# A change to a kernel

A Trainium2 kernel in Tile for eight cores. Each change is traced through the code before it is run; then its result is given, and at the end why.

## The inputs

From the reference program:

~~~python
kernel_name = 'mk_flamingo_gated_d1_seqx_r8_244991'
~~~

The reference program's inputs, by name, type and shape, before any split over the cores:

~~~text
x: bfloat16 [2, 512, 128]
ctx_768: bfloat16 [2, 154, 96]
g_xattn: bfloat16 [1]
g_ffn: bfloat16 [1]
L0_xattn_Wq: bfloat16 [128, 128]
L0_xattn_bq: bfloat16 [128]
L0_xattn_Wk: bfloat16 [96, 128]
L0_xattn_bk: bfloat16 [128]
L0_xattn_Wv: bfloat16 [96, 128]
L0_xattn_bv: bfloat16 [128]
L0_xattn_Wo: bfloat16 [128, 128]
L0_xattn_bo: bfloat16 [128]
L0_ffn_gate_w: bfloat16 [128, 8]
L0_ffn_w1: bfloat16 [8, 128, 512]
L0_ffn_b1: bfloat16 [8, 512]
L0_ffn_w2: bfloat16 [8, 512, 128]
L0_ffn_b2: bfloat16 [8, 128]
~~~

## The kernel

This version passes the check below.

~~~python
from concourse import mybir
BF = mybir.dt.bfloat16
F16 = mybir.dt.float16
F32 = mybir.dt.float32
AF = mybir.ActivationFunctionType
OP = mybir.AluOpType
AX = mybir.AxisListType
ET = mybir.EngineType
def input_shard_spec():
    return {
        "x": ("core_a", ("core_b", "hbm"), None),
        "ctx_768": ("core_a", None, None),
    }
def kernel(tc, ins, outs):
    nc = tc.nc
    out = outs[0]
    pe, dve, act, pool, sp = nc.tensor, nc.vector, nc.scalar, nc.gpsimd, nc.sync
    with tc.sbuf_pool(name="sb", bufs=1) as sb, tc.psum_pool(name="ps", bufs=1) as ps:
        def S(shape, dt, name):
            return sb.tile(shape, dt, name=name)
        def P(shape, dt, name, bank):
            return ps.tile(shape, dt, name=name, offset=bank * 2048)
        ident = S([128, 128], BF, "ident")
        onesb = S([128, 128], BF, "onesb")
        cmat = S([128, 128], BF, "cmat")
        x_s = S([128, 128], BF, "x_s")
        c_s = S([77, 192], BF, "c_s")
        wk = S([97, 128], BF, "wk")
        wv = S([97, 128], BF, "wv")
        wq = S([128, 128], BF, "wq")
        wo = S([128, 128], BF, "wo")
        bq = S([128, 128], BF, "bq")
        tie = S([128, 8], BF, "tie")
        bo = S([128, 1], BF, "bo")
        gw = S([128, 8], BF, "gw")
        g2 = S([128, 2], BF, "g2")
        w1 = S([128, 8, 512], BF, "w1")
        w2 = S([128, 8, 4, 128], BF, "w2")
        b1z = S([128, 512], BF, "b1z")
        b2z = S([128, 128], BF, "b2z")
        eps = S([128, 1], F32, "eps")
        cT = S([97, 256], BF, "cT")
        Vm = S([128, 4, 160], F16, "Vm")
        Vr = S([128, 4, 32], F16, "Vr")
        OM = S([128, 160], F16, "OM")
        OR = S([128, 32], F16, "OR")
        ohP = S([128, 4, 32], F16, "ohP")
        mask = S([128, 4], F32, "mask")
        mr = S([128, 4], F32, "mr")
        mrd = S([128, 32], F32, "mrd")
        mh = S([128, 16], F32, "mh")
        w1_d = ins["L0_ffn_w1"].rearrange("e d h -> d e h")
        w2_d = ins["L0_ffn_w2"].rearrange("e (p c) d -> p e (c d)", c=4)
        Km = [S([128, 128], F16, f"Km{j}") for j in range(4)]
        Pm = [S([128, 4, 128], BF, f"Pm{j}") for j in range(5)]
        sc = float(8 ** -0.5)
        M = S([128, 264], F16, "M")
        KR = S([128, 16, 32], F16, "KR")
        with tc.manual_schedule(engines={ET.PE, ET.Activation, ET.DVE, ET.Pool, ET.SP}):
            act.preload_act_table_set("natural_log_exp_and_others")
            dve.memset(onesb[:], 1.0)
            dve.memset(bq[:], 0.0)
            sp.dma_start(out=x_s[:], in_=ins["x"][0, :, :])
            sp.dma_start(out=wq[:], in_=ins["L0_xattn_Wq"][:, :])
            sp.dma_start(out=c_s[:], in_=ins["ctx_768"][0, :, :].rearrange("(p t) d -> p (t d)", t=2))
            sp.dma_start(out=wk[0:96, :], in_=ins["L0_xattn_Wk"][:, :])
            sp.dma_start(out=wk[96:97, :], in_=ins["L0_xattn_bk"][:].unsqueeze(0))
            sp.dma_start(out=g2[:, 0:1], in_=ins["g_xattn"][:].unsqueeze(0).to_broadcast([128, 1]))
            sp.dma_start(out=g2[:, 1:2], in_=ins["g_ffn"][:].unsqueeze(0).to_broadcast([128, 1]))
            sp.dma_start(out=wv[0:96, :], in_=ins["L0_xattn_Wv"][:, :])
            sp.dma_start(out=wo[:], in_=ins["L0_xattn_Wo"][:, :])
            pool.affine_select(ident[:], onesb[:], pattern=[[-1, 128]], compare_op=OP.is_equal, fill=0.0, base=0, channel_multiplier=1)
            pool.dma_start(out=bq[0:1, :], in_=ins["L0_xattn_bq"][:].unsqueeze(0))
            pool.dma_start(out=wv[96:97, :], in_=ins["L0_xattn_bv"][:].unsqueeze(0))
            pool.memset(b1z[:], -1e30)
            pool.dma_start(out=gw[:], in_=ins["L0_ffn_gate_w"][:, :])
            pool.dma_start(out=bo[:], in_=ins["L0_xattn_bo"][:].unsqueeze(1))
            for g in range(4):
                (sp, pool)[g % 2].dma_start(out=b1z[34 * g : 34 * g + 2, :], in_=ins["L0_ffn_b1"][2 * g : 2 * g + 2, :])
            pool.memset(OR[:], 0.0)
            for g in range(4):
                pool.memset(OR[32 * g : 32 * g + 26, 8 * g : 8 * g + 8], 1.0)
            for e in range(8):
                pool.memset(tie[:, e : e + 1], -e * 2.0**-31)
            pool.memset(b2z[:], 0.0)
            pool.dma_start(out=b2z[0:8, :], in_=ins["L0_ffn_b2"][:, :])
            pool.memset(ohP[:], 0.0)
            for i in range(2):
                e = slice(4 * i, 4 * i + 4)
                sp.dma_start(out=w1[:, e, :], in_=w1_d[:, e, :])
                sp.dma_start(out=w2[:, e, :, :].rearrange("p e c d -> p e (c d)"), in_=w2_d[:, e, :])
            dve.memset(eps[:], 1e-5)
            dve.memset(cT[:], 0.0)
            dve.memset(cT[96:97, 0:128], 1.0)
            dve.memset(cT[96:97, 128:256].rearrange("p (g k) -> p g k", g=4)[:, :, 0:26], 1.0)
            dve.memset(Vm[:], 0.0)
            dve.memset(OM[:], 0.0)
            dve.memset(OM[:].rearrange("p (j f) -> p j f", f=40)[:, :, 0:8], 1.0)
            dve.tensor_reduce(mask[:], ident[:].rearrange("p (q j d) -> p j q d", q=4, j=4), AX.XY, OP.add)
            dve.tensor_reduce(mh[:], ident[:].rearrange("p (h d) -> p h d", h=16), AX.X, OP.add)
            dve.tensor_reduce(mr[:], ident[:].rearrange("p (r k) -> p r k", r=4), AX.X, OP.add)
            dve.tensor_copy(mrd[:].rearrange("p (r d) -> p r d", r=4), mr[:].unsqueeze(2).to_broadcast([128, 4, 8]))
            act.activation(cmat[:], ident[:], AF.Copy, bias=-1.0 / 128)
            act.activation(M[:, 0:128], ident[:], AF.Copy, bias=-1.0 / 128)
            act.activation(M[:, 136:264], ident[:], AF.Copy)
            def dummy(k, t):
                for _ in range(k):
                    pe.matmul(t, lhsT=onesb[:], rhs=onesb[:])
            def dummy_cols(k, t):
                for _ in range(k):
                    for q in range(4):
                        pe.matmul(t[32 * q : 32 * q + 32, :], lhsT=onesb[:, 0:32], rhs=onesb[:], skip_group_check=True)
            p_R = P([128, 4, 128], F32, "p_R", 4)
            p_d = p_R[:, 0, :]
            dummy(16, p_d)
            p_xT = P([128, 128], BF, "p_xT", 0)
            pe.transpose(p_xT[:], x_s[:], ident[:])
            st1 = S([128, 6], F32, "st1")
            ag1 = S([128, 2], F32, "ag1")
            dve.bn_stats(st1[:], x_s[:])
            dve.bn_aggr(ag1[:], st1[:])
            xT = S([128, 128], BF, "xT")
            act.activation(xT[:], p_xT[:], AF.Copy)
            p_cs = P([128, 128], F32, "p_cs", 3)
            dummy(2, p_d)
            pe.matmul(p_cs[:], lhsT=onesb[:], rhs=wq[:])
            ln1 = S([128, 1], F32, "ln1")
            rs1 = S([128, 1], F32, "rs1")
            act.activation(ln1[:], ag1[:, 1:2], AF.Ln, bias=eps[:])
            csm = S([128, 128], F32, "csm")
            dve.tensor_tensor(csm[:], p_cs[:], ag1[:, 0:1].to_broadcast([128, 128]), OP.mult)
            act.activation(rs1[:], ln1[:], AF.Exp, scale=-0.5)
            p_XW = P([128, 128], F32, "p_XW", 2)
            dummy(1, p_d)
            pe.matmul(p_XW[:], lhsT=xT[:], rhs=wq[:])
            p_cT = P([96, 160], BF, "p_cT", 1)
            pe.transpose(p_cT[:, 0:77], c_s[:, 0:96], ident[0:77, 0:77])
            pe.transpose(p_cT[:, 80:157], c_s[:, 96:192], ident[0:77, 0:77])
            XW = S([128, 128], F16, "XW")
            dve.tensor_tensor(XW[:], p_XW[:], csm[:], OP.subtract)
            dg1 = S([128, 128], F16, "dg1")
            dve.tensor_scalar(dg1[:], ident[:], rs1[:], None, OP.mult)
            ga = S([128, 2], F32, "ga")
            gsn = S([128, 2], F32, "gsn")
            gt = S([128, 2], F32, "gt")
            ge = S([128, 2], F32, "ge")
            gd = S([128, 2], F32, "gd")
            gr = S([128, 2], F32, "gr")
            gn = S([128, 2], F32, "gn")
            cTv = p_cT[:].rearrange("p (t k) -> p t k", t=2)
            act.activation(cT[0:96, 0:128].rearrange("p (t k) -> p t k", t=2), cTv[:, :, 0:64], AF.Copy)
            act.activation(
                cT[0:96, 128:256].rearrange("p (g k) -> p g k", g=4)[:, :, 0:26].rearrange("p g (t k) -> p g t k", t=2),
                cTv[:, :, 64:77].unsqueeze(1).to_broadcast([96, 4, 2, 13]),
                AF.Copy,
            )
            p_Q = P([128, 128], F32, "p_Q", 5)
            p_K = P([128, 160], F32, "p_K", 7)
            p_V = P([128, 256], F32, "p_V", 6)
            dummy(5, p_d)
            pe.matmul(p_K[:, 0:128], lhsT=wk[:], rhs=cT[:, 0:128], skip_group_check=True)
            pe.matmul(p_K[:, 128:160], lhsT=wk[:], rhs=cT[:, 128:160], skip_group_check=True)
            pe.matmul(p_Q[:], lhsT=bq[:], rhs=onesb[:], start=True, stop=False)
            pe.matmul(p_Q[:], lhsT=XW[:], rhs=dg1[:], start=False, stop=True)
            QT = S([128, 128], F16, "QT")
            act.activation(QT[:], p_Q[:], AF.Copy)
            def keys(j):
                dve.scalar_tensor_tensor(Km[j][:], p_K[:, 0:128], 1.0, mask[:, j : j + 1].to_broadcast([128, 128]), OP.mult, OP.mult)
            keys(0)
            keys(1)
            dve.scalar_tensor_tensor(ga[:], g2[:], -1.0, g2[:], OP.mult, OP.max)
            dve.tensor_scalar(gsn[:], g2[:], 0.0, 2.0, OP.is_ge, OP.mult)
            act.activation(ge[:], ga[:], AF.Exp, scale=-2.0)
            p_S = P([128, 4, 512], F32, "p_S", 0)
            def scores(j0):
                for j in (j0, j0 + 1):
                    for q in range(4):
                        s = slice(32 * q, 32 * q + 32)
                        pe.matmul(p_S[:, q, 128 * j : 128 * j + 128], lhsT=Km[j][s, 0:128], rhs=QT[s, :])
            p_Z = P([128, 128], F32, "p_Z", 6)
            def exp(j):
                if j < 4:
                    act.activation(Pm[j][:], p_S[:, :, 128 * j : 128 * j + 128], AF.Exp, scale=sc)
                else:
                    act.activation(Pm[4][:], p_R[:], AF.Exp, scale=sc)
            def values(j):
                if j < 4:
                    kw = dict(start=j == 0, stop=j == 3, skip_group_check=True)
                    for q in range(4):
                        s = slice(32 * q, 32 * q + 32)
                        pe.matmul(p_Z[s, :], lhsT=OM[:, 32 * j : 32 * j + 32], rhs=Pm[j][:, q, :], **kw)
                    for q in range(4):
                        s = slice(32 * q, 32 * q + 32)
                        pe.matmul(p_O[s, :], lhsT=Vm[:, q, 32 * j : 32 * j + 32], rhs=Pm[j][:, q, :], **kw)
                else:
                    kw = dict(start=False, stop=False, skip_group_check=True)
                    for c in range(4):
                        s = slice(32 * c, 32 * c + 32)
                        pe.matmul(p_Z[s, :], lhsT=OR[:], rhs=Pm[4][:, c, :], **kw)
                    for c in range(4):
                        s = slice(32 * c, 32 * c + 32)
                        pe.matmul(p_O[s, :], lhsT=Vr[:, c, :], rhs=Pm[4][:, c, :], **kw)
            woT = S([128, 128], BF, "woT")
            WoM = S([128, 264], F16, "WoM")
            bog = S([128, 128], F16, "bog")
            Mlo = S([128, 8], BF, "Mlo")
            WoMlo = S([128, 8], BF, "WoMlo")
            dummy(3, p_d)
            scores(0)
            pe.matmul(p_V[:, 0:128], lhsT=cT[:, 0:128], rhs=wv[:], skip_group_check=True)
            pe.matmul(p_V[:, 128:256], lhsT=cT[:, 128:256], rhs=wv[:], skip_group_check=True)
            dummy(5, p_Q[:])
            exp(0)
            dve.scalar_tensor_tensor(
                KR[:],
                p_K[:, 128:160].unsqueeze(1).to_broadcast([128, 16, 32]),
                1.0,
                mh[:].unsqueeze(2).to_broadcast([128, 16, 32]),
                OP.mult,
                OP.mult,
            )
            keys(2)
            keys(3)
            dve.tensor_copy(
                Vm[:].rearrange("p q (j f) -> p q j f", f=40)[:, :, :, 0:8],
                p_V[:, 0:128].rearrange("p (q j d) -> p q j d", q=4, j=4),
            )
            dve.scalar_tensor_tensor(
                Vr[:],
                p_V[:, 128:256].rearrange("p (c f) -> p c f", c=4),
                1.0,
                mrd[:].unsqueeze(1).to_broadcast([128, 4, 32]),
                OP.mult,
                OP.mult,
            )
            for c in range(4):
                pe.matmul(p_R[:, c, :], lhsT=KR[:, 4 * c : 4 * c + 4, :], rhs=QT[:])
            exp(1)
            p_oT = P([128, 136], F32, "p_oT", 7)
            pe.matmul(p_oT[:, 0:128], lhsT=wo[:], rhs=ident[:], skip_group_check=True)
            pe.matmul(p_oT[:, 128:136], lhsT=cmat[:], rhs=gw[:], skip_group_check=True)
            dummy(5, p_Q[:])
            scores(2)
            p_O = P([128, 128], F32, "p_O", 5)
            values(0)
            exp(4)
            exp(2)
            dve.tensor_copy(woT[:], p_oT[:, 0:128])
            dve.tensor_scalar(M[:, 128:136], p_oT[:, 128:136], 0.5, None, OP.mult)
            dve.tensor_scalar(gd[:], ge[:], 1.0, None, OP.add)
            dve.tensor_scalar(gn[:], ge[:], -1.0, 1.0, OP.mult, OP.add)
            dve.scalar_tensor_tensor(Mlo[:], p_oT[:, 128:136], 0.5, M[:, 128:136], OP.mult, OP.subtract)
            dve.reciprocal(gr[:], gd[:])
            dve.scalar_tensor_tensor(gn[:], gsn[:], -1.0, gn[:], OP.add, OP.mult)
            dve.tensor_tensor(gt[:], gn[:], gr[:], OP.mult)
            dve.scalar_tensor_tensor(bog[:], bo[:].to_broadcast([128, 128]), 1.0, gt[:, 0:1].to_broadcast([128, 128]), OP.mult, OP.mult)
            values(1)
            values(4)
            p_wm = P([128, 264], F32, "p_wm", 7)
            pe.matmul(p_wm[:], lhsT=woT[:], rhs=M[:], start=True, stop=False, skip_group_check=True)
            pe.matmul(p_wm[:, 128:136], lhsT=woT[:], rhs=Mlo[:], start=False, stop=True, skip_group_check=True)
            dve.tensor_scalar(WoM[:], p_wm[:], gt[:, 0:1], None, OP.mult)
            dve.scalar_tensor_tensor(WoMlo[:], p_wm[:, 128:136], gt[:, 0:1], WoM[:, 128:136], OP.mult, OP.subtract)
            exp(3)
            values(2)
            dummy_cols(4, p_R[:, 0, :])
            values(3)
            p_C = P([128, 128], F32, "p_C", 7)
            p_X = P([128, 136], F32, "p_X", 4)
            kw = dict(start=False, stop=False, skip_group_check=True)
            for t, c in ((p_C, slice(0, 128)), (p_X, slice(128, 264))):
                pe.matmul(t[:], lhsT=xT[:], rhs=M[:, c], start=True, stop=False, skip_group_check=True)
                pe.matmul(t[:], lhsT=bog[:], rhs=M[:, c], **kw)
            pe.matmul(p_X[:, 0:8], lhsT=xT[:], rhs=Mlo[:], **kw)
            pe.matmul(p_X[:, 0:8], lhsT=onesb[:], rhs=tie[:], **kw)
            pe.matmul(p_X[:, 0:8], lhsT=bog[:], rhs=Mlo[:], **kw)
            p_CT = P([128, 128], F32, "p_CT", 0)
            pe.matmul(p_CT[:], lhsT=M[:, 0:128], rhs=xT[:], start=True, stop=False)
            pe.matmul(p_CT[:], lhsT=M[:, 0:128], rhs=bog[:], start=False, stop=False)
            p_h = [P([128, 4, 128], F32, f"p_h{i}", i) for i in range(1, 4)]
            p_d = p_h[2][:, 0, :]
            lnZ = S([128, 128], F32, "lnZ")
            rZ = S([128, 128], F32, "rZ")
            oT = S([128, 128], F16, "oT")
            act.activation(lnZ[:], p_Z[:], AF.Ln)
            act.activation(rZ[:], lnZ[:], AF.Exp, scale=-1.0)
            dve.tensor_tensor(oT[:], p_O[:], rZ[:], OP.mult)
            dummy(4, p_d)
            pe.matmul(p_C[:], lhsT=oT[:], rhs=WoM[:, 0:128], start=False, stop=True, skip_group_check=True)
            pe.matmul(p_X[:], lhsT=oT[:], rhs=WoM[:, 128:264], **kw)
            pe.matmul(p_X[:, 0:8], lhsT=oT[:], rhs=WoMlo[:], start=False, stop=True, skip_group_check=True)
            pe.matmul(p_CT[:], lhsT=WoM[:, 0:128], rhs=oT[:], start=False, stop=True)
            dummy(9, p_d)
            sq = S([128, 128], F32, "sq")
            ssq = S([128, 1], F32, "ssq")
            ln2 = S([128, 1], F32, "ln2")
            rs2 = S([128, 1], F32, "rs2")
            rs2h = S([128, 1], F16, "rs2h")
            dmA = [S([128, 128], BF, f"dmA{t}") for t in range(2)]
            mx = S([128, 1], F32, "mx")
            mx2 = S([128, 2], F32, "mx2")
            mA = S([128, 2], F32, "mA")
            x1T = S([128, 128], F16, "x1T")
            ohT = S([128, 128], F16, "ohT")
            xnT = [S([128, 128], F16, f"xnT{t}") for t in range(2)]
            act.activation(sq[:], p_C[:], AF.Square, accum_out=ssq[:])
            dve.tensor_reduce(mx[:], p_X[:, 0:8], AX.X, OP.max)
            dve.tensor_reduce(mx2[:], p_X[:, 0:8].rearrange("p (i t) -> p t i", t=2), AX.X, OP.max)
            dve.tensor_tensor(mA[:], mx2[:], mx[:].to_broadcast([128, 2]), OP.is_equal)
            dve.tensor_tensor(
                ohP[:, :, 0:8],
                p_X[:, 0:8].unsqueeze(1).to_broadcast([128, 4, 8]),
                mx[:].unsqueeze(2).to_broadcast([128, 4, 8]),
                OP.is_equal,
            )
            for t in range(2):
                (dve, pool)[t].tensor_tensor(dmA[t][:], ident[:], mA[:, t : t + 1].to_broadcast([128, 128]), OP.mult)
            p_oh = P([128, 128], F32, "p_oh", 6)
            pe.matmul(p_oh[:], lhsT=ohP[:].rearrange("p g e -> p (g e)"), rhs=ident[:])
            dve.tensor_copy(ohT[:], p_oh[:])
            act.activation(ln2[:], ssq[:], AF.Ln, scale=1.0 / 128, bias=eps[:])
            act.activation(x1T[:], p_CT[:], AF.Copy)
            act.activation(rs2h[:], ln2[:], AF.Exp, scale=-0.5)
            p_h.insert(0, P([128, 4, 128], F32, "p_h0", 0))
            act.preload_act_table_set("gelu_and_others")
            p_n = [P([128, 128], F32, f"p_n{t}", (5, 7)[t]) for t in range(2)]
            for t in range(2):
                pe.matmul(p_n[t][:], lhsT=rs2h[:].to_broadcast([128, 128]), rhs=dmA[t][:])
            for t in range(2):
                dve.tensor_tensor(xnT[t][:], p_n[t][:], x1T[:], OP.mult)
            b1v = b1z[:].rearrange("p (m c) -> p m c", c=4)
            for c in range(4):
                for i in range(4):
                    s = slice(32 * i, 32 * i + 8)
                    pe.matmul(p_h[i][:, c, :], lhsT=b1v[s, :, c], rhs=ohT[s, :], start=c == 0, stop=False, skip_group_check=True)
            td = S([128, 8], F32, "td")
            tr = S([128, 8], F32, "tr")
            te = S([128, 8], F32, "te")
            ts = S([128, 1], F32, "ts")
            tw = S([128, 1], F32, "tw")
            sg = S([128, 1], F32, "sg")
            gAB = S([128, 2], F32, "gAB")
            x1r = S([128, 128], F32, "x1r")
            dve.tensor_copy(x1r[:], p_X[:, 8:136])
            hx = S([128, 1], F32, "hx")
            th = S([128, 8], F32, "th")
            dve.tensor_copy(rs2[:], rs2h[:])
            dve.scalar_tensor_tensor(hx[:], mx[:], -1.0, rs2[:], OP.mult, OP.mult)
            def router():
                act.activation(th[:], p_X[:, 0:8], AF.Tanh, scale=rs2[:], bias=hx[:])
                dve.tensor_scalar(td[:], th[:], -1.0, 1.0, OP.mult, OP.add)
                dve.reciprocal(tr[:], td[:])
                dve.scalar_tensor_tensor(te[:], th[:], 1.0, tr[:], OP.add, OP.mult)
                dve.tensor_reduce(ts[:], te[:], AX.X, OP.add)
                dve.reciprocal(tw[:], ts[:])
                dve.tensor_tensor(sg[:], tw[:], gt[:, 1:2], OP.mult)
                dve.tensor_scalar(gAB[:], mA[:], sg[:], None, OP.mult)
            p_B = P([128, 128], F32, "p_B", 7)
            base = S([128, 128], F32, "base")
            h = []
            for i in range(4):
                for t in range(2):
                    w1v = w1[:, 2 * i + t, :].rearrange("p (m c) -> p m c", c=4)
                    for c in range(4):
                        pe.matmul(p_h[i][:, c, :], lhsT=w1v[:, :, c], rhs=xnT[t][:], start=False, stop=t == 1 and c == 3, skip_group_check=True)
                hi = S([128, 4, 128], BF, f"h{i}")
                act.activation(hi[:], p_h[i][:], AF.Gelu)
                h.append(hi)
                if i == 0:
                    router()
            pe.matmul(p_B[:], lhsT=ohT[:], rhs=b2z[:])
            dve.scalar_tensor_tensor(base[:], p_B[:], sg[:], x1r[:], OP.mult, OP.add)
            p_Y = [P([128, 128], F32, f"p_Y{t}", (5, 6)[t]) for t in range(2)]
            for i, t in ((0, 0), (0, 1), (1, 0), (1, 1), (2, 0), (3, 0), (2, 1), (3, 1)):
                for c in range(4):
                    pe.matmul(p_Y[t][:], lhsT=h[i][:, c, :], rhs=w2[:, 2 * i + t, c, :], start=i == 0 and c == 0, stop=i == 3 and c == 3)
            accA = S([128, 128], F32, "accA")
            acc = S([128, 128], BF, "mine")
            dve.scalar_tensor_tensor(accA[:], p_Y[0][:], gAB[:, 0:1], base[:], OP.mult, OP.add)
            dve.scalar_tensor_tensor(acc[:], p_Y[1][:], gAB[:, 1:2], accA[:], OP.mult, OP.add)
        every = S([128, 1024], BF, "every")
        with tc.collective(replica_groups=[list(range(8))], shared_outs=[every[:]], sems=1) as cc:
            (recv,) = cc.sems
            cc.remote_dma_broadcast_einops(every[:], acc[:], remote_sem=recv, repeat="R (p f) d -> S (R p) (f d)", sizes={"f": 8})
            cc.wait_inc(recv, 16, acquire=[every[:]])
        nc.sync.dma_start(out=out[:, :, :].flatten().rearrange("(p f) -> p f", p=128), in_=every[:])
~~~

## The check

Each version is built for the chip and then run in the instruction-level simulator with its race detector on. The run must end, and the outputs must be finite and agree with the reference within bounds. A version can fail by a data race, a semaphore race, a deadlock, NaN or inf, wrong values, a read of memory that it has not written, or a refusal by the build. The simulator fills memory that was never written with NaN and refuses most reads of bytes that still belong to an earlier tile. Tile gives a tile its slot at its first write; tiles of one tag take their slots in the order in which the code first writes them, while other ready work may be reordered; a deadlock over slots is found when the kernel is built.

## Change 1, to the kernel above

~~~diff
--- before.py
+++ after.py
@@ -49,6 +49,12 @@
         mr = S([128, 4], F32, "mr")
         mrd = S([128, 32], F32, "mrd")
         mh = S([128, 16], F32, "mh")
+        mhb = S([128, 32], BF, "mhb")
+        sq2 = S([128, 2, 160], BF, "sq2")
+        kc = S([128, 160], F16, "kc")
+        n2 = S([32, 2], F32, "n2")
+        bad = S([128, 1], BF, "bad")
+        fl = S([1, 1], mybir.dt.int32, "fl")
         w1_d = ins["L0_ffn_w1"].rearrange("e d h -> d e h")
         w2_d = ins["L0_ffn_w2"].rearrange("e (p c) d -> p e (c d)", c=4)
         Km = [S([128, 128], F16, f"Km{j}") for j in range(4)]
@@ -83,6 +89,9 @@
             for e in range(8):
                 pool.memset(tie[:, e : e + 1], -e * 2.0**-31)
             pool.memset(b2z[:], 0.0)
+            pool.memset(mhb[:], 0.0)
+            pool.memset(sq2[:, 1, 128:160], 0.0)
+            pool.memset(bad[:], 0.0)
             pool.dma_start(out=b2z[0:8, :], in_=ins["L0_ffn_b2"][:, :])
             pool.memset(ohP[:], 0.0)
             for i in range(2):
@@ -97,9 +106,6 @@
             dve.memset(OM[:], 0.0)
             dve.memset(OM[:].rearrange("p (j f) -> p j f", f=40)[:, :, 0:8], 1.0)
             dve.tensor_reduce(mask[:], ident[:].rearrange("p (q j d) -> p j q d", q=4, j=4), AX.XY, OP.add)
-            dve.tensor_reduce(mh[:], ident[:].rearrange("p (h d) -> p h d", h=16), AX.X, OP.add)
-            dve.tensor_reduce(mr[:], ident[:].rearrange("p (r k) -> p r k", r=4), AX.X, OP.add)
-            dve.tensor_copy(mrd[:].rearrange("p (r d) -> p r d", r=4), mr[:].unsqueeze(2).to_broadcast([128, 4, 8]))
             act.activation(cmat[:], ident[:], AF.Copy, bias=-1.0 / 128)
             act.activation(M[:, 0:128], ident[:], AF.Copy, bias=-1.0 / 128)
             act.activation(M[:, 136:264], ident[:], AF.Copy)
@@ -119,6 +125,7 @@
             ag1 = S([128, 2], F32, "ag1")
             dve.bn_stats(st1[:], x_s[:])
             dve.bn_aggr(ag1[:], st1[:])
+            dve.tensor_reduce(mh[:], ident[:].rearrange("p (h d) -> p h d", h=16), AX.X, OP.add)
             xT = S([128, 128], BF, "xT")
             act.activation(xT[:], p_xT[:], AF.Copy)
             p_cs = P([128, 128], F32, "p_cs", 3)
@@ -129,6 +136,7 @@
             act.activation(ln1[:], ag1[:, 1:2], AF.Ln, bias=eps[:])
             csm = S([128, 128], F32, "csm")
             dve.tensor_tensor(csm[:], p_cs[:], ag1[:, 0:1].to_broadcast([128, 128]), OP.mult)
+            dve.tensor_reduce(mr[:], ident[:].rearrange("p (r k) -> p r k", r=4), AX.X, OP.add)
             act.activation(rs1[:], ln1[:], AF.Exp, scale=-0.5)
             p_XW = P([128, 128], F32, "p_XW", 2)
             dummy(1, p_d)
@@ -140,6 +148,8 @@
             dve.tensor_tensor(XW[:], p_XW[:], csm[:], OP.subtract)
             dg1 = S([128, 128], F16, "dg1")
             dve.tensor_scalar(dg1[:], ident[:], rs1[:], None, OP.mult)
+            dve.tensor_copy(mrd[:].rearrange("p (r d) -> p r d", r=4), mr[:].unsqueeze(2).to_broadcast([128, 4, 8]))
+            dve.tensor_copy(mhb[:, 0:16], mh[:])
             ga = S([128, 2], F32, "ga")
             gsn = S([128, 2], F32, "gsn")
             gt = S([128, 2], F32, "gt")
@@ -211,6 +221,11 @@
             pe.matmul(p_V[:, 128:256], lhsT=cT[:, 128:256], rhs=wv[:], skip_group_check=True)
             dummy(5, p_Q[:])
             exp(0)
+            dve.tensor_copy(kc[:], p_K[:])
+            for j in (2, 3):
+                pool.tensor_tensor(Km[j][:], kc[:, 0:128], mask[:, j : j + 1].to_broadcast([128, 128]), OP.mult)
+            pool.tensor_tensor(sq2[:, 0, :], kc[:], kc[:], OP.mult)
+            pool.tensor_tensor(sq2[:, 1, 0:128], QT[:], QT[:], OP.mult)
             dve.scalar_tensor_tensor(
                 KR[:],
                 p_K[:, 128:160].unsqueeze(1).to_broadcast([128, 16, 32]),
@@ -219,8 +234,6 @@
                 OP.mult,
                 OP.mult,
             )
-            keys(2)
-            keys(3)
             dve.tensor_copy(
                 Vm[:].rearrange("p q (j f) -> p q j f", f=40)[:, :, :, 0:8],
                 p_V[:, 0:128].rearrange("p (q j d) -> p q j d", q=4, j=4),
@@ -253,9 +266,13 @@
             dve.reciprocal(gr[:], gd[:])
             dve.scalar_tensor_tensor(gn[:], gsn[:], -1.0, gn[:], OP.add, OP.mult)
             dve.tensor_tensor(gt[:], gn[:], gr[:], OP.mult)
-            dve.scalar_tensor_tensor(bog[:], bo[:].to_broadcast([128, 128]), 1.0, gt[:, 0:1].to_broadcast([128, 128]), OP.mult, OP.mult)
             values(1)
+            pool.tensor_tensor(bog[:], bo[:].to_broadcast([128, 128]), gt[:, 0:1].to_broadcast([128, 128]), OP.mult)
             values(4)
+            p_n2 = P([32, 320], F32, "p_n2", 4)
+            pe.matmul(p_n2[:], lhsT=mhb[:], rhs=sq2[:].rearrange("p t k -> p (t k)"))
+            dve.tensor_reduce(n2[:], p_n2[:].rearrange("p (t k) -> p t k", t=2), AX.X, OP.max)
+            pool.tensor_scalar(bad[0:32, :], n2[:, 0:1], n2[:, 1:2], 0.001, OP.mult, OP.is_ge)
             p_wm = P([128, 264], F32, "p_wm", 7)
             pe.matmul(p_wm[:], lhsT=woT[:], rhs=M[:], start=True, stop=False, skip_group_check=True)
             pe.matmul(p_wm[:, 128:136], lhsT=woT[:], rhs=Mlo[:], start=False, stop=True, skip_group_check=True)
@@ -263,8 +280,10 @@
             dve.scalar_tensor_tensor(WoMlo[:], p_wm[:, 128:136], gt[:, 0:1], WoM[:, 128:136], OP.mult, OP.subtract)
             exp(3)
             values(2)
-            dummy_cols(4, p_R[:, 0, :])
             values(3)
+            p_f = P([128, 1], F32, "p_f", 1)
+            pe.matmul(p_f[:], lhsT=onesb[:], rhs=bad[:])
+            dve.tensor_copy(fl[:], p_f[0:1, :])
             p_C = P([128, 128], F32, "p_C", 7)
             p_X = P([128, 136], F32, "p_X", 4)
             kw = dict(start=False, stop=False, skip_group_check=True)
@@ -277,8 +296,7 @@
             p_CT = P([128, 128], F32, "p_CT", 0)
             pe.matmul(p_CT[:], lhsT=M[:, 0:128], rhs=xT[:], start=True, stop=False)
             pe.matmul(p_CT[:], lhsT=M[:, 0:128], rhs=bog[:], start=False, stop=False)
-            p_h = [P([128, 4, 128], F32, f"p_h{i}", i) for i in range(1, 4)]
-            p_d = p_h[2][:, 0, :]
+            p_d = P([128, 128], F32, "p_dd", 3)[:]
             lnZ = S([128, 128], F32, "lnZ")
             rZ = S([128, 128], F32, "rZ")
             oT = S([128, 128], F16, "oT")
@@ -286,6 +304,54 @@
             act.activation(rZ[:], lnZ[:], AF.Exp, scale=-1.0)
             dve.tensor_tensor(oT[:], p_O[:], rZ[:], OP.mult)
             dummy(4, p_d)
+            lim = 10000.0 / sc
+            def guarded():
+                ma = S([128, 4], F32, "ma")
+                mb = S([128, 4], F32, "mb")
+                sK = S([128, 512], F32, "sK")
+                rK = S([128, 128], F32, "rK")
+                mq = S([128, 4, 32], BF, "mq")
+                Of = S([128, 128], F32, "Of")
+                Zl = S([128, 128], F32, "Zl")
+                Zr = S([128, 128], F32, "Zr")
+                for q in range(4):
+                    s = slice(32 * q, 32 * q + 32)
+                    p_a = P([128, 512], F32, f"p_a{q}", 1)
+                    p_b = P([128, 512], F32, f"p_b{q}", 2)
+                    p_c = P([128, 384], F32, f"p_c{q}", 3)
+                    for j in range(4):
+                        c = slice(128 * j, 128 * j + 128)
+                        pe.matmul(p_a[:, c], lhsT=Km[j][s, :], rhs=QT[s, :], skip_group_check=True)
+                        pe.matmul(p_b[:, c], lhsT=QT[s, :], rhs=Km[j][s, :], skip_group_check=True)
+                    kr = KR[:, 4 * q : 4 * q + 4, :]
+                    pe.matmul(p_c[:, 0:128], lhsT=QT[:], rhs=kr, skip_group_check=True)
+                    pe.matmul(p_c[:, 128:256], lhsT=kr, rhs=QT[:], skip_group_check=True)
+                    dve.tensor_reduce(ma[:], p_b[:].rearrange("p (j k) -> p j k", j=4), AX.X, OP.max)
+                    dve.tensor_reduce(mb[:], p_c[:, 0:128].rearrange("p (j k) -> p j k", j=4)[:, :, 0:26], AX.X, OP.max)
+                    dve.tensor_scalar(sK[:], p_a[:], lim, -lim, OP.min, OP.max)
+                    dve.tensor_scalar(rK[:], p_c[:, 128:256], lim, -lim, OP.min, OP.max)
+                    dve.tensor_tensor(ma[:], ma[:], mb[:], OP.max)
+                    dve.tensor_scalar(mq[:], ma[:].unsqueeze(2).to_broadcast([128, 4, 32]), lim, -lim, OP.min, OP.max)
+                    for j in range(4):
+                        pe.matmul(p_b[:, 128 * j : 128 * j + 128], lhsT=mq[:, j, 0:1].to_broadcast([128, 128]), rhs=ident[:], skip_group_check=True)
+                    pe.matmul(p_c[:, 256:384], lhsT=mq[:].rearrange("p j k -> p (j k)"), rhs=ident[:], skip_group_check=True)
+                    for a, m in ((sK[:], p_b[:]), (rK[:], p_c[:, 256:384])):
+                        dve.tensor_tensor(a, a, m, OP.subtract)
+                        dve.tensor_scalar(a, a, 100.0, None, OP.min)
+                    for j in range(4):
+                        act.activation(Pm[j][:, q, :], sK[:, 128 * j : 128 * j + 128], AF.Exp, scale=sc)
+                    act.activation(Pm[4][:, q, :], rK[:], AF.Exp, scale=sc)
+                for j in (0, 4, 1, 2, 3):
+                    values(j)
+                act.activation(Zl[:], p_Z[:], AF.Ln)
+                act.activation(Zr[:], Zl[:], AF.Exp, scale=-1.0)
+                act.activation(Of[:], p_O[:], AF.Copy)
+                pool.tensor_tensor(oT[:], Of[:], Zr[:], OP.mult)
+            flag = nc.values_load(fl[0:1, 0:1], engines=[ET.PE, ET.Activation, ET.DVE, ET.Pool], skip_runtime_bounds_check_because="only compared with zero")
+            with tc.If(flag != 0, preferred_fallthrough_block=False):
+                guarded()
+            p_h = [P([128, 4, 128], F32, f"p_h{i}", i) for i in range(1, 4)]
+            p_d = p_h[2][:, 0, :]
             pe.matmul(p_C[:], lhsT=oT[:], rhs=WoM[:, 0:128], start=False, stop=True, skip_group_check=True)
             pe.matmul(p_X[:], lhsT=oT[:], rhs=WoM[:, 128:264], **kw)
             pe.matmul(p_X[:, 0:8], lhsT=oT[:], rhs=WoMlo[:], start=False, stop=True, skip_group_check=True)
~~~

### Trace

1. The hunks, in order.
 - New SBUF tiles `mhb`, `sq2`, `kc`, `n2`, `bad`, `fl`, all small.
 - Pool memsets of `mhb`, `sq2[:, 1, 128:160]` and `bad`.
 - The reductions `mh` and `mr` and the copy `mrd` move later on DVE; `mhb[:, 0:16]` is copied from `mh`.
 - `keys(2)` and `keys(3)` go. Pool builds Km[2] and Km[3] from `kc`, and both halves of `sq2`.
 - `bog` moves to Pool. `p_n2` is added in bank 4, with `n2` and `bad`.
 - `dummy_cols` goes. `p_f` (bank 1) and `fl` are added.
 - `p_h` is created later, and `p_dd` (bank 3) takes the dummies.
 - `guarded()`, `values_load` and `tc.If` are added, with tiles in banks 1, 2 and 3.

2. Moved reductions. `mh` is now written after `bn_aggr`. Its readers are the `mhb` copy and `KR`, both later on DVE. `mr` precedes `mrd`, and `mrd` precedes `Vr`. `mhb` columns 16:32 come from the Pool memset. Every byte has a writer before its first read.

3. Pool work on keys. `dve.tensor_copy(kc[:], p_K[:])` reads 160 columns, all written by the two p_K matmuls (0:128 and 128:160). The Trainium skill's PSUM page says GpSimd cannot access PSUM. The inputs of Pool's added compute are `kc`, `mask`, `QT`, `bo`, `gt`, `n2`, `Of` and `Zr`, all SBUF tiles, and its outputs are SBUF tiles too, so none breaks that rule. `sq2` is filled by 160, 128 and 32 columns, so all 320 are written.

4. Could the Pool detour close a cycle? PE `scores(2)` waits for Pool's Km[2] and Km[3], which wait for DVE's `kc`. DVE issues `kc` right after `keys(1)` and the gate operations, and it needs only p_K. Pool's `bog` waits for `gt`. DVE reaches `gt` after `woT`, which needs p_oT, and p_oT precedes `scores(2)` on PE. `p_n2` on PE waits for `sq2` and for `exp(4)`, the last reader of p_R in bank 4. `exp(4)` stands before `exp(2)` on ACT and needs only p_R. DVE's `n2` waits for `p_n2`, and WoM after it waits for p_wm, issued after p_n2. Every edge points back in program order.

5. Bank 4 and bank 1. `p_n2` is [32, 320] F32, 1280 bytes, inside 2048. It is read by `n2` before p_X starts in bank 4. The removed `dummy_cols` wrote p_R, which would have collided in lifetime with p_n2, and no later line names p_R in the main path. `p_f` overlaps p_S (banks 0 to 3), whose last reader `exp(3)` is issued earlier. The column copied to `fl` is a sum of 0 or 1 values, exact in int32.

6. Flag value. `bad[0:32]` is n2[:,0]*n2[:,1] >= 0.001. The rows for 16 heads hold maximum squared norms of K and Q, and their product will normally exceed 0.001. Rows 16 to 31 are 0 and give 0. So the branch is expected to be taken and `guarded()` must itself be right. If it is not taken, the main path's `oT` stands.

7. Guarded loop, q = 0. `p_a[:, c]` repeats the p_S product for each j: keys by queries. `p_b[:, c]` swaps the operands: queries by keys. `p_c[:, 0:128]` is queries by (4 heads, 32 keys), and its view keeps 0:26. Thus `ma` is the maximum over 128 + 26 = 154 keys, per query and head. For j = 3 the slice is 384:512, still one bank; p_c is 384 × 4 = 1536 bytes. q = 3 uses rows 96:128 and KR[:, 12:16, :], the last heads.

8. Is the subtracted maximum oriented correctly? `lhsT=mq[:, j, 0:1].to_broadcast` against `ident` gives out[m, n] = mq[n, j], the query's maximum in every key row, matching sK's (key, j·query). For rK, `lhsT` is mq as (j k), giving out[(j,k), n] = mq[n, j], matching kr's row order. The bf16 rounding of mq is the same in both and cancels in the ratio of p_O to p_Z. After `min` with 100 the exponent is at most about 35, within bf16 range.

9. Padding rows 26 to 31 of rK: their K columns are zero, since cT is zero there including row 96. Scores are finite. OR covers rows 32g to 32g+26 only, and Vr is zero there, so nothing leaks.

10. PSUM reuse in the loop. p_b is overwritten by the mq matmuls only after `mq`, which follows the `ma` reduce reading p_b. `p_c[:, 256:384]` starts afresh, clearing bits across its bank, but earlier columns were consumed by `mb` and `rK` and nothing accumulates in them. At q = 1 the next p_a, p_b, p_c reuse banks 1, 2, 3, ordered by tile release. The open groups p_CT (bank 0), p_X (4) and p_C (7) lie in other banks, so no `first_mm` in the branch touches their bits.

11. Second `values`. Order 0, 4, 1, 2, 3: j = 0 starts, j = 4 accumulates, j = 3 stops, as in the main path. p_Z and p_O were read by lnZ and the first `oT`, and banks 5 and 6 get new tiles only at p_n and p_oh, after the branch. Pool then overwrites all of `oT`, before its PE readers. Ln and Exp use the set already preloaded, with gelu loaded later.

12. DVE operands: `tensor_tensor(a, a, m)` has one SBUF and one PSUM input, within the one-PSUM-input rule the Trainium skill gives for VectorE. Could `rhs=kr` with three dimensions against a two-dimensional output be refused? Both have 128 free elements, and p_R's `lhsT` already passes the same slice unflattened; the printed lines do not show the check for the moving side.

13. The flag is loaded on PE, Activation, DVE and Pool, exactly the engines with instructions in `guarded()`. SP has none there. How the builder joins semaphores after a branch inside the manual schedule is not printed. After the branch `p_h` covers banks 1 to 3 and `p_h[2]` is still bank 3, as before.

14. Weighing. No certain fault emerges. The remaining risks are the builder's treatment of the branch and the three-dimensional `rhs`. The riskiest new access is the reuse of p_b for the broadcast maxima, closed by `mq` depending on the `ma` reduce. The forecast is a pass.

Verdict before the run: it passes the check (chance of passing: 69 in 100).

### Result

The version passed the check.

## Why change 1 passed

A near version deadlocked:

~~~text
concourse.bass_interp.DeadlockException: Deadlock detected!
Tile p_c0_441 (needed by I-430, BassTileConditionalBlock from kernel.py::351) is waiting for a slot of tag 'offset=6144 bytes=2048 bufs=1 align_bytes=32' of pool 'ps' (bufs=1); all of that tag's slots are held by p_dd_413.
If the tiles on a line above must be live at the same time, raise bufs= for their tag or give some of them another tag.
If tiles on the same bytes must be live at the same time, give one of them other bytes, for example with offset= or a larger ring window.
[cut]
~~~

From that version to this one:

~~~diff
--- before.py
+++ after.py
@@ -351,4 +351,6 @@
             with tc.If(flag != 0, preferred_fallthrough_block=False):
                 guarded()
+            p_h = [P([128, 4, 128], F32, f"p_h{i}", i) for i in range(1, 4)]
+            p_d = p_h[2][:, 0, :]
             pe.matmul(p_C[:], lhsT=oT[:], rhs=WoM[:, 0:128], start=False, stop=True, skip_group_check=True)
             pe.matmul(p_X[:], lhsT=oT[:], rhs=WoM[:, 128:264], **kw)
@@ -386,5 +388,5 @@
             act.activation(x1T[:], p_CT[:], AF.Copy)
             act.activation(rs2h[:], ln2[:], AF.Exp, scale=-0.5)
-            p_h = [P([128, 4, 128], F32, f"p_h{i}", i) for i in range(4)]
+            p_h.insert(0, P([128, 4, 128], F32, "p_h0", 0))
             act.preload_act_table_set("gelu_and_others")
             p_n = [P([128, 128], F32, f"p_n{t}", (5, 7)[t]) for t in range(2)]
~~~

The easiest place to break was bank 3, where `p_dd` and the branch's `p_c0` to `p_c3` share one slot.

In this version `p_dd` is last used by `dummy(4, p_d)`, before `tc.If`. After the branch, `p_d = p_h[2][:, 0, :]` rebinds the name, so `dummy(9, p_d)` writes `p_h3`, a new tile first written after the branch. `p_dd` can therefore be released before the branch needs the bank.

The near version lacked that rebinding, and built `p_h` only later, over `range(4)`. There `dummy(9, p_d)`, which follows the branch, still wrote `p_dd`. The message shows the result: `p_c0_441`, needed by I-430, the `BassTileConditionalBlock`, waits for the slot at offset 6144 (3 × 2048, bank 3) held by `p_dd_413`. The release depends on every accessor of the tile, and one accessor came after the block that was waiting. The message names the holder; that `dummy(9, p_d)` kept it is read from the code.

The deciding rule comes from the message and the code: the conditional block is scheduled as one unit and itself waits for the slot of a tile inside it, so where `tc.manual_schedule` keeps the written order, as here, a tile used on both sides of it cannot share a slot of `bufs=1` with a tile inside it. The deadlock was found at build, so no program was run.

On a chip. No chip run of this version is shown, and a pass in the simulator leaves that open.

The trace in hindsight. The forecast was right. Step 11's "as in the main path" holds only for which j starts, accumulates and stops: the main path's order is 0, 1, 4, 2, 3. The steps that carry the pass are 4, for the Pool detour, and 10, for PSUM reuse inside the loop, but the real risk was missed.

Step 10 orders banks 1, 2 and 3 between trips by "tile release" and never asks which tile holds bank 3 before the first trip: `p_dd`, last written by `dummy(4, p_d)`. Step 13 sees that "`p_h[2]` is still bank 3" without noting that this rebinding frees `p_dd`. Step 14 names the reuse of `p_b` instead.

The pass settles the doubt of step 12 on `rhs=kr`, and that of step 13 on the join for the path that the flag took; both rested on left-out builder code. Step 6's "normally exceed 0.001" is a guess: the inputs' scale is not printed, so the pass alone does not show that `guarded()` ran.

To carry over. When a change adds a conditional block that takes PSUM tiles at fixed offsets, list for each bank that those tiles take the tile that holds it before the block and check that its last access, warm-up matmuls through a reused name included, comes before the block.
